# Block-listing stage of the routed experts: scratch layout inside xn, ordering of its DVE steps, and the place of the picked biases

A Trainium2 kernel in raw Bass, reviewed for correctness before it was run.

## The reference

~~~python
import numpy as np
import jax
import jax.numpy as jnp
def _softmax(x, axis=-1):
    return jax.nn.softmax(x, axis=axis)
def _gelu(x):
    return jax.nn.gelu(x, approximate=True)
def _silu(x):
    return jax.nn.silu(x)
def _sigmoid(x):
    return jax.nn.sigmoid(x)
def _layernorm(x, axis=-1, eps=1e-05):
    m = jnp.mean(x, axis=axis, keepdims=True)
    v = jnp.var(x, axis=axis, keepdims=True)
    return (x - m) / jnp.sqrt(v + eps)
def _scatter_add(tgt, idx, src, axis=0):
    return tgt.at[idx].add(src)
def _segment_sum(src, seg, n):
    return jax.ops.segment_sum(src, seg, n)
kernel_name = 'mk_prb_d1_jaxref_r8_8be2cf'
def setup_inputs(seed: int=0):
    np.random.seed(seed)
    _w = jnp.asarray
    def _L0_attn_setup():
        import jax, jax.numpy as jnp
        import numpy as np
        N_EMBD = 128
        N_HEAD = 16
        HEAD_DIM = N_EMBD // N_HEAD
        KV_RANK = 32
        Q_RANK = 64
        ROPE_DIM = 32
        B, T = (2, 256)
        EPS = 1e-06
        def _rope_tables(T, dim):
            inv_freq = 1.0 / 10000.0 ** (np.arange(0, dim, 2, dtype=np.float32) / dim)
            t = np.arange(T, dtype=np.float32)
            freqs = np.outer(t, inv_freq)
            emb = np.concatenate([freqs, freqs], -1)
            return (jnp.asarray(np.cos(emb)), jnp.asarray(np.sin(emb)))
        def _apply_rope(x, cos, sin):
            d2 = x.shape[-1] // 2
            x1, x2 = (x[..., :d2], x[..., d2:])
            rot = jnp.concatenate([-x2, x1], axis=-1)
            return x * cos[None, None, :, :] + rot * sin[None, None, :, :]
        key = jax.random.key(seed)
        ks = jax.random.split(key, 10)
        def w(k, fan_in, fan_out):
            return jax.random.normal(k, (fan_in, fan_out), dtype=jnp.float32) * fan_in ** (-0.5)
        return {'x': jax.random.normal(ks[0], (B, T, N_EMBD), dtype=jnp.float32), 'W_kv': w(ks[1], N_EMBD, KV_RANK), 'g_kv': jnp.ones((KV_RANK,), dtype=jnp.float32), 'W_kdec': w(ks[2], KV_RANK, N_HEAD * HEAD_DIM), 'W_vdec': w(ks[3], KV_RANK, N_HEAD * HEAD_DIM), 'W_q': w(ks[4], N_EMBD, Q_RANK), 'W_qdec': w(ks[5], Q_RANK, N_HEAD * HEAD_DIM), 'W_krope': w(ks[6], N_EMBD, N_HEAD * ROPE_DIM), 'W_qrope': w(ks[7], Q_RANK, N_HEAD * ROPE_DIM), 'W_o': w(ks[8], N_HEAD * HEAD_DIM, N_EMBD)}
    _L0_attn_in = _L0_attn_setup()
    def _L0_ffn_setup():
        import jax, jax.numpy as jnp
        import numpy as np
        B, S, H = (2, 256, 128)
        F = 512
        E = 8
        TOP_K = 2
        SHARED_SCALE = 0.1
        EPS = 1e-09
        def _moe_forward(x3, Wg, W1, b1, W2, b2, Ws1, bs1, Ws2, bs2):
            b, s, h = x3.shape
            x = x3.reshape(-1, h)
            T = x.shape[0]
            logits = x @ Wg
            probs = jax.nn.softmax(logits, axis=-1)
            vals, idx = jax.lax.top_k(probs, TOP_K)
            weights = vals / (jnp.sum(vals, axis=-1, keepdims=True) + EPS)
            cw = jnp.zeros((T, E), dtype=x.dtype).at[jnp.arange(T)[:, None], idx].set(weights)
            hpre = jnp.einsum('th,ehf->tef', x, W1) + b1
            act = jax.nn.silu(hpre)
            y = jnp.einsum('tef,efh->teh', act, W2) + b2
            out = jnp.einsum('te,teh->th', cw, y)
            shared = jax.nn.silu(x @ Ws1 + bs1) @ Ws2 + bs2
            out = out + SHARED_SCALE * shared
            return out.reshape(b, s, h)
        key = jax.random.key(seed)
        ks = jax.random.split(key, 10)
        sc = 0.02
        return {'hidden_states': jax.random.normal(ks[0], (B, S, H), dtype=jnp.float32), 'Wg': jax.random.normal(ks[1], (H, E), dtype=jnp.float32) * sc, 'W1': jax.random.normal(ks[2], (E, H, F), dtype=jnp.float32) * sc, 'b1': jnp.zeros((E, F), dtype=jnp.float32), 'W2': jax.random.normal(ks[3], (E, F, H), dtype=jnp.float32) * sc, 'b2': jnp.zeros((E, H), dtype=jnp.float32), 'Ws1': jax.random.normal(ks[4], (H, F), dtype=jnp.float32) * sc, 'bs1': jnp.zeros((F,), dtype=jnp.float32), 'Ws2': jax.random.normal(ks[5], (F, H), dtype=jnp.float32) * sc, 'bs2': jnp.zeros((H,), dtype=jnp.float32)}
    _L0_ffn_in = _L0_ffn_setup()
    _d = {'L0_attn_x': _L0_attn_in['x'], 'L0_attn_W_kv': _L0_attn_in['W_kv'], 'L0_attn_g_kv': _L0_attn_in['g_kv'], 'L0_attn_W_kdec': _L0_attn_in['W_kdec'], 'L0_attn_W_vdec': _L0_attn_in['W_vdec'], 'L0_attn_W_q': _L0_attn_in['W_q'], 'L0_attn_W_qdec': _L0_attn_in['W_qdec'], 'L0_attn_W_krope': _L0_attn_in['W_krope'], 'L0_attn_W_qrope': _L0_attn_in['W_qrope'], 'L0_attn_W_o': _L0_attn_in['W_o'], 'L0_ffn_Wg': _L0_ffn_in['Wg'], 'L0_ffn_W1': _L0_ffn_in['W1'], 'L0_ffn_b1': _L0_ffn_in['b1'], 'L0_ffn_W2': _L0_ffn_in['W2'], 'L0_ffn_b2': _L0_ffn_in['b2'], 'L0_ffn_Ws1': _L0_ffn_in['Ws1'], 'L0_ffn_bs1': _L0_ffn_in['bs1'], 'L0_ffn_Ws2': _L0_ffn_in['Ws2'], 'L0_ffn_bs2': _L0_ffn_in['bs2']}
    _x0 = _d['L0_attn_x']
    _d['L0_attn_x'] = jax.random.normal(jax.random.fold_in(jax.random.key(seed), 1), (16, 256, 128), dtype=_x0.dtype)
    del _x0
    return _d
def reference(L0_attn_x, L0_attn_W_kv, L0_attn_g_kv, L0_attn_W_kdec, L0_attn_W_vdec, L0_attn_W_q, L0_attn_W_qdec, L0_attn_W_krope, L0_attn_W_qrope, L0_attn_W_o, L0_ffn_Wg, L0_ffn_W1, L0_ffn_b1, L0_ffn_W2, L0_ffn_b2, L0_ffn_Ws1, L0_ffn_bs1, L0_ffn_Ws2, L0_ffn_bs2):
    def _L0_attn_ref(x, W_kv, g_kv, W_kdec, W_vdec, W_q, W_qdec, W_krope, W_qrope, W_o):
        import jax, jax.numpy as jnp
        import numpy as np
        N_EMBD = 128
        N_HEAD = 16
        HEAD_DIM = N_EMBD // N_HEAD
        KV_RANK = 32
        Q_RANK = 64
        ROPE_DIM = 32
        B, T = (2, 256)
        EPS = 1e-06
        def _rope_tables(T, dim):
            inv_freq = 1.0 / 10000.0 ** (np.arange(0, dim, 2, dtype=np.float32) / dim)
            t = np.arange(T, dtype=np.float32)
            freqs = np.outer(t, inv_freq)
            emb = np.concatenate([freqs, freqs], -1)
            return (jnp.asarray(np.cos(emb)), jnp.asarray(np.sin(emb)))
        def _apply_rope(x, cos, sin):
            d2 = x.shape[-1] // 2
            x1, x2 = (x[..., :d2], x[..., d2:])
            rot = jnp.concatenate([-x2, x1], axis=-1)
            return x * cos[None, None, :, :] + rot * sin[None, None, :, :]
        Bx, Tx, C = x.shape
        kv_c = x @ W_kv
        kv_c = kv_c * jax.lax.rsqrt(jnp.mean(kv_c * kv_c, axis=-1, keepdims=True) + EPS) * g_kv
        q_c = x @ W_q
        def heads(y, d):
            return y.reshape(Bx, Tx, N_HEAD, d).transpose(0, 2, 1, 3)
        k_content = heads(kv_c @ W_kdec, HEAD_DIM)
        v = heads(kv_c @ W_vdec, HEAD_DIM)
        q_content = heads(q_c @ W_qdec, HEAD_DIM)
        k_rope = heads(x @ W_krope, ROPE_DIM)
        q_rope = heads(q_c @ W_qrope, ROPE_DIM)
        cos, sin = _rope_tables(Tx, ROPE_DIM)
        q_rope = _apply_rope(q_rope, cos, sin)
        k_rope = _apply_rope(k_rope, cos, sin)
        q = jnp.concatenate([q_content, q_rope], axis=-1)
        k = jnp.concatenate([k_content, k_rope], axis=-1)
        scale = 1.0 / jnp.sqrt(jnp.float32(q.shape[-1]))
        scores = jnp.einsum('bhqd,bhkd->bhqk', q, k) * scale
        causal = jnp.tril(jnp.ones((Tx, Tx), dtype=bool))
        scores = jnp.where(causal[None, None], scores, jnp.float32(-jnp.inf))
        attn = jax.nn.softmax(scores, axis=-1)
        out = jnp.einsum('bhqk,bhkd->bhqd', attn, v)
        out = out.transpose(0, 2, 1, 3).reshape(Bx, Tx, N_HEAD * HEAD_DIM)
        return out @ W_o
    def _L0_ffn_ref(hidden_states, Wg, W1, b1, W2, b2, Ws1, bs1, Ws2, bs2):
        import jax, jax.numpy as jnp
        import numpy as np
        B, S, H = (2, 256, 128)
        F = 512
        E = 8
        TOP_K = 2
        SHARED_SCALE = 0.1
        EPS = 1e-09
        def _moe_forward(x3, Wg, W1, b1, W2, b2, Ws1, bs1, Ws2, bs2):
            b, s, h = x3.shape
            x = x3.reshape(-1, h)
            T = x.shape[0]
            logits = x @ Wg
            probs = jax.nn.softmax(logits, axis=-1)
            vals, idx = jax.lax.top_k(probs, TOP_K)
            weights = vals / (jnp.sum(vals, axis=-1, keepdims=True) + EPS)
            cw = jnp.zeros((T, E), dtype=x.dtype).at[jnp.arange(T)[:, None], idx].set(weights)
            hpre = jnp.einsum('th,ehf->tef', x, W1) + b1
            act = jax.nn.silu(hpre)
            y = jnp.einsum('tef,efh->teh', act, W2) + b2
            out = jnp.einsum('te,teh->th', cw, y)
            shared = jax.nn.silu(x @ Ws1 + bs1) @ Ws2 + bs2
            out = out + SHARED_SCALE * shared
            return out.reshape(b, s, h)
        return _moe_forward(hidden_states, Wg, W1, b1, W2, b2, Ws1, bs1, Ws2, bs2)
    x = L0_attn_x
    xn = _layernorm(x, axis=-1)
    x = x + _L0_attn_ref(xn, L0_attn_W_kv, L0_attn_g_kv, L0_attn_W_kdec, L0_attn_W_vdec, L0_attn_W_q, L0_attn_W_qdec, L0_attn_W_krope, L0_attn_W_qrope, L0_attn_W_o) + _L0_ffn_ref(xn, L0_ffn_Wg, L0_ffn_W1, L0_ffn_b1, L0_ffn_W2, L0_ffn_b2, L0_ffn_Ws1, L0_ffn_bs1, L0_ffn_Ws2, L0_ffn_bs2)
    return x
_drawn_inputs = setup_inputs
def setup_inputs(seed=0):
    import zlib
    import numpy as np
    out = dict(_drawn_inputs(seed))
    spreads = {'L0_attn_g_kv': (1.0, 0.2),
     'L0_ffn_b1': (0.0, 0.504),
     'L0_ffn_b2': (0.0, 0.1),
     'L0_ffn_bs1': (0.0, 0.8),
     'L0_ffn_bs2': (0.0, 0.8)}
    factors = {'L0_ffn_Ws1': 8.0, 'L0_ffn_Ws2': 8.0}
    for name, (base, spread) in spreads.items():
        noise = np.random.default_rng([zlib.crc32(name.encode()), seed]).standard_normal(out[name].shape)
        drawn = base * np.exp(spread * noise) if base else spread * noise
        out[name] = jnp.asarray(drawn.astype(out[name].dtype))
    for name, factor in factors.items():
        out[name] = (out[name] * factor).astype(out[name].dtype)
    return out
~~~

## The kernel before

This version failed with a data race:

~~~text
RaceCondition: Single-core race (core 0)
WRITE(xn) without proper synchronization with prior op READ(xn) which is DVE instruction #1212, but this WRITE is only synchronized with DVE instructions through #1210.
Prior Instruction I-7771 : DVE TensorTensor out=[dt.float32@xn_set+690:[[4096, 128], [1, 736]]] in=[dt.float32@xn_set+506:[[4096, 128], [8, 23], [0, 4], [1, 8]], dt.float32@bias_set:[[45, 128], [0, 23], [1, 4], [4, 8]]] op=AluOpType.mult  update:S[dve_router_steps]++1
Current Instruction I-7772 : DVE TensorTensor out=[dt.float32@xn_set+506:[[4096, 128], [1, 184]]] in=[dt.float32@xn_set+506:[[4096, 128], [1, 184]], dt.float32@bias_set+36:[[45, 128], [0, 23], [1, 8]]] op=AluOpType.mult  update:S[dve_router_steps]++1
~~~

Parts that the change does not touch are left out, as marked.

~~~python
import math
from contextlib import ExitStack
import concourse.bass as bass
from concourse import mybir
F32 = mybir.dt.float32
F32R = mybir.dt.float32r
BF16 = mybir.dt.bfloat16
I32 = mybir.dt.int32
U32 = mybir.dt.uint32
ALU = mybir.AluOpType
ACT = mybir.ActivationFunctionType
AX = mybir.AxisListType
P = 128
B, T, C = 16, 256, 128
NT = T // P
TILES = B * NT
H, DC, DR = 16, 8, 32
D = DC + DR
HD = H * DC
RKV, RQ = 32, 64
E, F = 8, 512
FC = F // P
NE = E + 1
SCALE = float(D) ** -0.5
NEG = -1.0e30
KQ = 3 * D
KK = KQ + 2
GH = H // 2
GW = GH * DC
SMW = RKV + RQ + E
DIAG = P + DC
LN_EPS, RMS_EPS, TOP_EPS = 1e-5, 1e-6, 1e-9
SMALL_STEPS, ROT_STEPS = 13, 2 * (4 + 2)
INIT = 1 + NT * 2 + NT + 4
STEPS = H
SHIFT = 3
PV_LAG = 2
UNITS_AT = {
# ... lines 39 to 45 left out
UNITS = [u for s in sorted(UNITS_AT) for u in UNITS_AT[s]]
MT_STEP = 1
PROJ_AT = {1: ("q", 0), 3: ("q", 1), 5: ("k", 0), 7: ("k", 1)}
ROT_AT = {2: ("q", 0), 4: ("q", 1), 6: ("k", 0), 8: ("k", 1)}
HIGH_AT = {3: ("q", 0), 5: ("q", 1), 6: ("k", 0), 9: ("k", 1)}
XN_STEP, NORM_STEP, XT_STEP, SM_STEP, QK_STEP = 8, 6, 9, 11, 15
BY_DVE = (("t", 0, "q", 0), ("t", 0, "q", 4), ("t", 1, "k", 4), ("t", 1, "q", 4))
INV_STEP = 8
ROUTE_AT = (0, 2, 4, 6, 8, 10, 14)
POS_STEP = 13
WO_STEP = 9
B_UNITS = len(UNITS) + 1
B_FREES = len(UNITS) // 2
PROJ_UNITS = 4 * NT
# ... lines 60 to 69 left out
SLOTS = 4 * P
NB = (2 * TILES * P - E) // SLOTS + E
CHUNKS = TILES // 4
PASSES = ([("s", 0), ("s", 1)] + [("r", i) for i in range(8)] + [("s", 2)] + [("r", i) for i in range(8, 16)] + [("s", 3)]
          + [("r", i) for i in range(16, NB)] + [("s", c) for c in range(4, CHUNKS)])
NP = len(PASSES)
CAP = TILES * P + SLOTS
FULL = 2 * TILES * P // SLOTS
ROWS = E * CAP + (NB - FULL) * SLOTS
FILLS = E + NB - FULL
GT = 8
GROUPS = TILES // GT
SEGS = GROUPS * E
READY = [2 * GT * P * (q + 1) // SLOTS + E - 1 for q in range(GROUPS)]
ADD_AT = {25: 0, 26: 1, 27: 2, 28: 3}
TABLE = 2 * GT * E * E // 2
W_TURN = -2
def at_least(eng, sem, value):
    if isinstance(value, int) and value <= 0:
        return
    eng.wait_ge(sem, value)
def known(b, last=B - 1):
    return not isinstance(b, int) or 0 <= b <= last
class Chain:
    def __init__(self, eng, sem, b, per_batch):
# ... lines 95 to 101 left out
def build(nc, x, W_kv, g_kv, W_kdec, W_vdec, W_q, W_qdec, W_krope, W_qrope, W_o,
# ... lines 103 to 105 left out
    parts_d = nc.dram_tensor("xn_parts", (P, 2, B * T), F32R).ap()
    rows_d = nc.dram_tensor("expert_rows", (ROWS, C), F32).ap()
    outs_d = nc.dram_tensor("expert_outs", (NB * SLOTS, C), F32).ap()
    w_d = nc.dram_tensor("weight_parts", (NE, P, 2, 2 * F), F32R).ap()
    with ExitStack() as ctx:
        def sb(name, shape, dt):
            return ctx.enter_context(nc.sbuf_tensor(name, shape, dt))
        def sem(name):
            return ctx.enter_context(nc.semaphore(name))
        xres = sb("xres", [P, TILES, C], F32)
        lg = sb("lg", [P, TILES, E], F32)
        xn = sb("xn", [P, TILES, C], F32)
        wb1 = [sb(f"wb1_{n}", [P, 2 * F], F32R) for n in range(2)]
        wb2 = [sb(f"wb2_{n}", [P, 2 * F], F32R) for n in range(2)]
        bias = sb("bias", [P, NE * FC + NE], F32)
        wo = sb("wo", [HD, C], F32)
        wsm = sb("wsm", [P, 2 * P], F32R)
# ... lines 123 to 132 left out
        QK = sb("QK", [P, 2, 2, H, T], F32R)
# ... lines 134 to 138 left out
        r = {s: sb(f"rot_{s}", [P, H, D], F32) for s in "qk"}
        t2 = sb("t2", [P, H, DR], F32)
        st6 = sb("st6", [P, NT, 6], F32)
        mv = sb("mv", [P, NT, 2], F32)
        rstd = sb("rstd", [P, NT], F32)
        mhalf = sb("mhalf", [P, NT], F32)
        unit = sb("unit", [P, H], F32)
        pace = sb("pace", [P, 1], F32)
        xhl = sb("xhl", [P, 2, 2, T], F32R)
        smt = sb("smt", [P, NT, SMW], F32)
        sq = sb("sq", [P, NT, RKV], F32)
        ss = sb("ss", [P, NT], F32)
        rs = sb("rs", [P, NT], F32)
        qs = sb("qs", [P, NT, 2, RQ], F32R)
        ks = sb("ks", [P, NT, 3, RKV], F32R)
        qsT = sb("qsT", [2 * RQ, NT, P], F32R)
        ksT = sb("ksT", [3 * RKV, NT, P], F32R)
        mx = sb("mx", [P, 4, H], F32)
        nhl = sb("nhl", [P, NT, 2, H], F32R)
        mT = sb("mT", [2 * H, T], F32R)
        numden = sb("numden", [P, 2, T], F32)
        num, den = numden[:, 0, :], numden[:, 1, :]
        oT = sb("oT", [P, T], F32)
        pr = sb("pr", [P, GT, E], F32)
        rank = sb("rank", [P, GT, E], F32)
        is2 = sb("is2", [P, GT, 2, E], F32)
        picked = sb("picked", [P, GT, E], BF16)
        carry = sb("carry", [P, GROUPS + 1, E], BF16)
        count = sb("count", [P, E], F32)
        rsm = sb("rsm", [P, 3, GT], F32)
        two = sb("two", [P, GT, 2], F32)
        wgt = sb("wgt", [P, TILES, 2], F32)
        place_of = sb("place_of", [P, TILES, 2], U32)
        out_at = sb("out_at", [P, TILES, 2], U32)
        tables = sb("tables", [P, TABLE], F32)
        ebase = sb("ebase", [P, E], F32)
        steps_c = sb("steps_c", [P, E], F32)
        seg_no = sb("seg_no", [P, SEGS + 1], F32)
        expert_no = sb("expert_no", [P, SEGS + 1], F32)
        block_no = seg_no[:, 0:NB]
        fill_row = sb("fill_row", [P, E], I32)
        block_e = sb("block_e", [P, NB], I32)
        block_row = sb("block_row", [P, NB], I32)
        tri8 = sb("tri8", [P, E, E], BF16)
        before = sb("before", [P, P], BF16)
        every = sb("every", [P, P], BF16)
        raw_kr = r["q"][:, :, :].rearrange("p h d -> p (h d)")[:, 0:H * DR]
        raw_qr = r["k"][:, :, :].rearrange("p h d -> p (h d)")[:, 0:H * DR]
        raw_sm = t2[:, :, :].rearrange("p h d -> p (h d)")[:, 0:SMW]
        raw_qd = t2[:, :, :].rearrange("p h d -> p (h d)")[:, P:P + HD]
        raw_kv = t2[0:3 * RKV, :, :].rearrange("p h d -> p (h d)")[:, 2 * P:2 * P + 2 * HD]
        g_rep = sq[0:3 * RKV, 0, 0:1]
        kv_hi = qs[0:3 * RKV, :, :, :].rearrange("p j a r -> p (j a r)")
        braw = numden[0:NE * FC + NE, 0, 0:P]
        w_raw = xn[:, TILES - GT:TILES, :].rearrange("p i c -> p (i c)")
        w_split = (wb1[0], wb2[0])
        cmp_gt, cmp_eq = (tables[:, i * GT * E * E // 2:(i + 1) * GT * E * E // 2].bitcast(BF16)
                          .rearrange("p (i a c) -> p i a c", a=E, c=E) for i in range(2))
        steps_i = oT[:, 0:SEGS + 1].bitcast(I32)
        prod = tables[:, 0:GT * 2 * E].rearrange("p (i k e) -> p i k e", k=2, e=E)
        found = tables[:, GT * 2 * E:GT * 2 * E + SEGS].rearrange("p (q e) -> p q e", e=E)
        work = xn[:, 0:22, :].rearrange("p i c -> p (i c)")
        kept = xn[:, 22:24, :].rearrange("p i c -> p (i c)")
        bsel = kept[:, 0:NB * (FC + 1)].rearrange("p (m c) -> p m c", c=FC + 1)
        zeros = vpad[:, NT * H * P:NT * H * P + P]
        flat = lambda t: t[:, :, :].rearrange("p h d -> p (h d)")
        stk_q = [flat(stk["q", j]) for j in range(NT)]
        stk_k = [flat(stk["k", j]) for j in range(NT)]
        xT = [stk_q[n][:, 0:2 * SLOTS].rearrange("p (a t) -> p a t", a=2) for n in range(2)]
        xb = [flat(r[n])[:, 0:SLOTS].rearrange("p (i c) -> p i c", i=4) for n in "qk"]
        ws1, ws2 = (stk_k[n][:, 0:2 * F] for n in range(2))
        aparts = QK[:, 0, :, :, :].rearrange("p a h t -> p (a h t)")[:, 0:2 * 2 * FC * SLOTS]\
            .rearrange("p (n a c t) -> p n a c t", n=2, a=2, c=FC)
        gy = QK[:, 1, :, :, :].rearrange("p a h t -> p (a h t)").bitcast(F32)\
            .rearrange("p (t k c) -> p t k c", t=TILES, k=2)
        yT = [vpad[:, n * SLOTS:(n + 1) * SLOTS] for n in range(2)]
        act = [vpad[:, (4 + c) * SLOTS:(5 + c) * SLOTS] for c in range(FC)]
        yb = [vpad[:, (2 + n) * SLOTS:(3 + n) * SLOTS].rearrange("p (i c) -> p i c", i=4) for n in range(2)]
        banks = [ctx.enter_context(nc.psum_tensor(f"bank{i}", [P, 512], F32)) for i in range(8)]
        B_PS, ST_PS, PV_PS = banks[2:4], banks[4:6], banks[6:8]
        def diagonal(start):
            return vpad[:, start:start + GH * DIAG].rearrange("p (h c) -> p h c", c=DIAG)[:, :, 0:DC]
        N_X = 4
        XL = TILES // N_X
        s_x = [sem(f"x{n}_loaded") for n in range(N_X)]
        s_wa = sem("attention_weights_loaded")
        s_wr = sem("rope_and_output_weights_loaded")
        s_wb = sem("biases_loaded")
        s_wl = sem("expert_weights_loaded")
        s_whi = sem("expert_weights_high_ready")
        s_wlo = sem("expert_weights_low_ready")
        s_wst = sem("expert_weights_stored")
        s_const = sem("constants_built")
        s_cast = sem("identities_cast")
        s_init = sem("buffers_preset")
        s_wsplit = sem("attention_weights_split")
        s_biasT = sem("biases_turned")
        s_bias = sem("biases_ready")
        s_xn = sem("xn_ready")
        s_var = sem("variance_ready")
        s_rstd = sem("deviation_inverted")
        s_ms = sem("mean_square_ready")
        s_rs = sem("mean_square_inverted")
        s_xh = sem("xn_high_ready")
        s_xl = sem("xn_low_ready")
        s_xst = [sem(f"xn_parts{i}_stored") for i in range(2)]
        s_smh = sem("small_high_read")
        s_small = sem("small_stacks_ready")
        s_smT = sem("small_stacks_turned")
        s_afill = sem("small_bank_filled")
        s_pfill = sem("projection_bank_filled")
        s_pfree = [sem(f"projection_bank{i}_free") for i in range(2)]
        s_bfill = sem("stack_bank_filled")
        s_bfree = [sem(f"stack_bank{i}_free") for i in range(2)]
        s_rot = {s: sem(f"rotated_{s}") for s in "qk"}
        s_v = sem("values_ready")
        s_hi = {s: sem(f"high_{s}_stacked") for s in "qk"}
        s_dup = {s: sem(f"high_{s}_stacked_again") for s in "qk"}
        s_lo = {s: sem(f"low_{s}_stacked") for s in "qk"}
        s_nm = sem("negative_max_ready")
        s_mT = sem("max_rows_ready")
        s_mrow = sem("max_rows_placed")
        s_st = sem("scores_done")
        s_exp = sem("probs_ready")
# ... lines 263 to 282 left out
        s_free = sem("free_rows_listed")
        s_bsel = sem("block_biases_picked")
        s_back = sem("return_places_ready")
        s_sc = [sem(f"rows{q}_scattered") for q in range(GROUPS)]
        s_fill = sem("free_slots_zeroed")
        s_w1 = [sem(f"first_weights{n}_loaded") for n in range(2)]
# ... lines 289 to 309 left out
        WA_LOADS = 4 + 5
        WB_LOADS = 4
# ... lines 312 to 316 left out
        def weights_at(b):
            return b - W_TURN if 0 <= b - W_TURN < NE else None
        def first_of(m):
            kind, i = PASSES[m]
# ... lines 321 to 335 left out
        def _(sp):
# ... lines 337 to 351 left out
            sp.dma_start(braw[0:E * FC, :], b1.rearrange("e (c p) -> (e c) p", p=P)).then_inc(s_wb, 16)
            sp.dma_start(braw[E * FC:NE * FC, :], bs1.rearrange("(c p) -> c p", p=P)).then_inc(s_wb, 16)
            sp.dma_start(braw[NE * FC:NE * FC + E, :], b2).then_inc(s_wb, 16)
            sp.dma_start(braw[NE * FC + E:NE * FC + NE, :], bs2.rearrange("(a h) -> a h", a=1)).then_inc(s_wb, 16)
            def load_raw(e):
                w1_src = W1[e] if e < E else Ws1
# ... lines 358 to 363 left out
            def turn(b, par):
# ... lines 365 to 373 left out
                if e is not None:
                    sp.wait_ge(s_whi, 2 * (e + 1))
                    sp.wait_ge(s_wlo, 2 * (e + 1))
                    for part in range(2):
                        sp.dma_start(w_d[e, :, part, :].bitcast(F32), w_split[part][:, :].bitcast(F32)).then_inc(s_wst, 16)
                    if e + 1 < NE:
                        load_raw(e + 1)
            run_turns(turn)
            for i in range(2):
                sp.wait_ge(s_xst[i], 8 * B)
            sp.wait_ge(s_wst, 2 * 16 * NE)
            sp.wait_ge(s_bfill, B * B_UNITS)
            sp.dma_start(ws1.bitcast(F32), w_d[E, :, 0, :].bitcast(F32)).then_inc(s_ws, 16)
# ... lines 387 to 392 left out
            def load_rows(r):
                if r < NB:
                    row = sp.value_load(block_row[0:1, r:r + 1], min_val=0, max_val=ROWS - SLOTS)
                    sp.dma_start(xb[r % 2], rows_d[bass.ds(row, SLOTS), :].rearrange("(p i) c -> p i c", i=4)).then_inc(s_xb[r % 2], 16)
            def load_weights(r, part):
                if r < NB:
                    e = sp.value_load(block_e[0:1, r:r + 1], min_val=0, max_val=E - 1)
                    src = w_d[bass.ds(e, 1), :, part, :].rearrange("a p c -> (a p) c").bitcast(F32)
# ... lines 401 to 410 left out
            for q in range(GROUPS):
                sp.wait_ge(s_sc[q], 16 * 2 * GT)
            sp.wait_ge(s_tab, 1)
            sp.wait_ge(s_fill, 16 * FILLS)
# ... lines 415 to 453 left out
        def _(pool):
# ... lines 455 to 508 left out
            def turn(b, par):
                for s in range(STEPS):
# ... lines 511 to 526 left out
                    if b - 1 >= 0 and group_at(b - 1) is not None:
# ... lines 528 to 531 left out
                        nc.gpsimd.indirect_dma_start(
                            out=rows_d, out_offset=bass.IndirectOffsetOnAxis(ap=place_of[:, t, k:k + 1], axis=0),
                            in_=xn[:, t, :], in_offset=None).then_inc(s_sc[q], 16)
            run_turns(turn)
            pool.wait_ge(s_pv, H * B)
# ... lines 537 to 546 left out
        def _(sc):
# ... lines 548 to 551 left out
            def turn(b, par):
                for s in range(STEPS):
# ... lines 554 to 567 left out
                    if b == -3 and s == SM_STEP + 2:
                        sc.wait_ge(s_biasT, 1)
                        act_f(bias[:, 0:NE * FC + E], banks[2][:, 0:NE * FC + E], ACT.Copy).then_inc(s_bias, 1)
                        act_f(bias[:, NE * FC + E:], banks[2][:, NE * FC + E:NE * FC + NE], ACT.Copy, scale=0.1)\
                            .then_inc(s_bias, 1)
                    if s == MT_STEP and known(b):
# ... lines 574 to 633 left out
            def bias_of(m, c):
                kind, i = PASSES[m]
                if kind == "r":
                    return bsel[:, i, c:c + 1]
                at = E * FC + c if c < FC else NE * FC + E
                return bias[:, at:at + 1]
            def activate(m):
                if m >= NP:
                    return
                for c in range(FC):
                    sc.wait_ge(s_l1, m * FC + c + 1)
                    at_least(sc, s_alo, (m - 1) * FC + c + 1)
                    act_f(act[c], banks[c][:, :], ACT.Silu, bias=bias_of(m, c)).then_inc(s_act[c], 1)
                    for d in ((), (0,), (1,), ())[c]:
                        if d == 0:
# ... lines 649 to 651 left out
            def add_bias(m):
                sc.wait_ge(s_l2, m + 1)
                at_least(sc, s_tr, m - 1)
                act_f(yT[m % 2], banks[4 + m % 2][:, :], ACT.Identity, scale=1.0 if is_routed(m) else 0.1,
                      bias=bias_of(m, FC)).then_inc(s_yt, 1)
            sc.wait_ge(s_bsel, 1)
            activate(0)
            for m in range(NP):
# ... lines 660 to 665 left out
        def _(dve):
            V = nc.vector
# ... lines 668 to 706 left out
            def normalised(b):
# ... lines 708 to 710 left out
                for j in range(NT):
                    at = slice(i + j, i + j + 1) if isinstance(b, int) else bass.ds(i + j, 1)
                    V.tensor_scalar(xn[:, at, :], xres[:, at, :], mv[:, j, 0:1], rstd[:, j:j + 1],
                                    ALU.subtract, ALU.mult).then_inc(s_xn, 1)
            def small_products(b, steps):
# ... lines 716 to 726 left out
                steps.need()
                steps.add(V.tensor_reduce(ss[:, :], sq[:, :, :], AX.X, ALU.add))
                steps.need()
                V.tensor_scalar(rs[:, :], ss[:, :], 1.0 / RKV, RMS_EPS, ALU.mult, ALU.add).then_inc(s_ms, 1)
# ... lines 731 to 783 left out
            def router(q, part):
# ... lines 785 to 789 left out
                if part == 0:
                    dve.wait_ge(c_a, 4 * (q + 1) * SMALL_STEPS)
                    if q:
                        steps.need()
                        dve.wait_ge(s_idx, q)
                    steps.add(V.tensor_reduce(top, lg[:, ts, :], AX.X, ALU.max))
                    steps.need()
                    V.tensor_tensor(pr[:, :, :], lg[:, ts, :], bc(top), ALU.subtract).then_inc(s_rt, 1)
                elif part == 1:
                    dve.wait_ge(s_exr, q + 1)
                    steps.add(V.tensor_reduce(tot, pr[:, :, :], AX.X, ALU.add))
                    steps.need()
                    steps.add(V.reciprocal(inv, tot))
# ... lines 803 to 805 left out
                elif part == 2:
                    mine = pr[:, :, :].unsqueeze(3).to_broadcast([P, GT, E, E])
                    other = pr[:, :, :].unsqueeze(2).to_broadcast([P, GT, E, E])
                    steps.add(V.tensor_tensor(cmp_gt[:, :, :, :], other, mine, ALU.is_gt))
                    steps.add(V.tensor_tensor(cmp_eq[:, :, :, :], other, mine, ALU.is_equal))
                    steps.need()
                elif part == 3:
                    steps.add(V.tensor_tensor(cmp_eq[:, :, :, :], cmp_eq[:, :, :, :],
                                              tri8[:, :, :].unsqueeze(1).to_broadcast([P, GT, E, E]), ALU.mult))
                    steps.need()
                    steps.add(V.tensor_tensor(cmp_gt[:, :, :, :], cmp_gt[:, :, :, :], cmp_eq[:, :, :, :], ALU.add))
                    steps.need()
                    steps.add(V.tensor_reduce(rank[:, :, :], cmp_gt[:, :, :, :], AX.X, ALU.add))
                    steps.need()
                elif part == 4:
                    for k in range(2):
                        steps.add(V.tensor_scalar(is2[:, :, k, :], rank[:, :, :], float(k), None, ALU.is_equal))
                    at_least(dve, s_pos, q)
                    steps.add(V.tensor_scalar(picked[:, :, :], rank[:, :, :], 2.0, None, ALU.is_lt))
                    steps.need()
                    steps.add(V.tensor_reduce(count[:, :], picked[:, :, :].rearrange("p i e -> p e i"), AX.X, ALU.add))
                    steps.need()
                    V.tensor_tensor(carry[:, q + 1, :], carry[:, q, :], count[:, :], ALU.add).then_inc(s_sel, 1)
                elif part == 5:
                    steps.add(V.tensor_tensor(prod[:, :, :, :], is2[:, :, :, :], twice(pr[:, :, :]), ALU.mult))
                    steps.need()
                    steps.add(V.tensor_reduce(two[:, :, :], prod[:, :, :, :], AX.X, ALU.add))
                    steps.need()
                    steps.add(V.tensor_tensor(tot, two[:, :, 0], two[:, :, 1], ALU.add))
                    steps.need()
                    steps.add(V.tensor_scalar(tot, tot, TOP_EPS, None, ALU.add))
                    steps.need()
                    steps.add(V.reciprocal(inv, tot))
                    steps.need()
                    steps.add(V.tensor_tensor(wgt[:, ts, :], two[:, :, :], inv.unsqueeze(2).to_broadcast([P, GT, 2]), ALU.mult))
                    steps.need()
                else:
                    dve.wait_ge(s_pos, q + 1)
                    if q == GROUPS - 1:
                        steps.add(V.tensor_copy(found, banks[1][:, GT * E:GT * E + SEGS].rearrange("p (q e) -> p q e", e=E)))
                    V.tensor_tensor(rank[:, :, :], banks[1][:, 0:GT * E].rearrange("p (i e) -> p i e", i=GT),
                                    ebase[:, :].unsqueeze(1).to_broadcast([P, GT, E]), ALU.add).then_inc(s_posr, 1)
                    dve.wait_ge(s_posr, q + 1)
                    steps.add(V.tensor_tensor(prod[:, :, :, :], is2[:, :, :, :], twice(rank[:, :, :]), ALU.mult))
                    steps.need()
                    steps.add(V.tensor_reduce(two[:, :, :], prod[:, :, :, :], AX.X, ALU.add))
                    steps.need()
                    V.tensor_copy(place_of[:, ts, :], two[:, :, :]).then_inc(s_idx, 1)
            def list_blocks():
                steps = router_steps
                used = [0]
                def take(*shape):
                    n = math.prod(shape)
                    t = work[:, used[0]:used[0] + n]
                    used[0] += n
                    return t if len(shape) == 1 else t.rearrange("p (a c) -> p a c", c=shape[1]) if len(shape) == 2 else \
                        t.rearrange("p (a c d) -> p a c d", c=shape[1], d=shape[2])
                upto = take(GROUPS + 1, E)
                size, start, end, first = (take(GROUPS, E) for _ in range(4))
                before_q, shift, seg, no, row = take(GROUPS), take(SEGS + 1), take(NB), take(NB), take(NB)
                moved, place, turned, step, limit = take(2 * TILES), take(2 * TILES), take(SEGS), take(SEGS), take(SEGS)
                last, chosen = take(E), take(NB, E)
                at = used[0]
                deep = take(GROUPS, E, E)
                used[0] = at
                sel, val = take(NB, SEGS + 1), take(NB, SEGS + 1)
                flat2 = lambda t: t.rearrange("p a c -> p (a c)")
                by_block = lambda t, w: t.unsqueeze(2).to_broadcast([P, NB, w])
                each = lambda t, w: t.unsqueeze(1).to_broadcast([P, NB, w])
                by_q = lambda t: t.unsqueeze(1).to_broadcast([P, GROUPS, E])
                steps.need()
                dve.wait_ge(s_idx, GROUPS)
                for q in range(GROUPS - 1):
                    dve.wait_ge(s_sc[q], 16 * 2 * GT)
                steps.add(V.memset(upto[:, 0, :], 0.0))
                steps.add(V.memset(shift[:, SEGS:SEGS + 1], float(E * CAP - FULL * SLOTS)))
                steps.add(V.tensor_tensor(deep, found.unsqueeze(3).to_broadcast([P, GROUPS, E, E]),
                                          steps_c[:, :].unsqueeze(1).unsqueeze(1).to_broadcast([P, GROUPS, E, E]), ALU.is_gt))
                steps.add(V.tensor_tensor(last, found[:, GROUPS - 1, :], ebase[:, :], ALU.add))
                steps.add(V.tensor_copy(place, place_of[:, :, :].rearrange("p t k -> p (t k)")))
                steps.need()
                steps.add(V.tensor_reduce(upto[:, 1:GROUPS + 1, :], deep, AX.X, ALU.add))
                V.tensor_copy(fill_row[:, :], last).then_inc(s_free, 1)
                steps.need()
                steps.add(V.tensor_tensor(size, upto[:, 1:GROUPS + 1, :], upto[:, 0:GROUPS, :], ALU.subtract))
                steps.add(V.tensor_reduce(before_q, upto[:, 0:GROUPS, :], AX.X, ALU.add))
                steps.need()
                steps.add(V.tensor_tensor(deep, tri8[:, :, :].unsqueeze(1).to_broadcast([P, GROUPS, E, E]),
                                          size.unsqueeze(2).to_broadcast([P, GROUPS, E, E]), ALU.mult))
                steps.need()
                steps.add(V.tensor_reduce(start, deep, AX.X, ALU.add))
                steps.need()
                steps.add(V.tensor_tensor(start, start, before_q.unsqueeze(2).to_broadcast([P, GROUPS, E]), ALU.add))
                steps.need()
                steps.add(V.tensor_tensor(end, start, size, ALU.add))
                steps.add(V.tensor_tensor(first, upto[:, 0:GROUPS, :], start, ALU.subtract))
                steps.need()
                steps.add(V.scalar_tensor_tensor(out=shift[:, 0:SEGS].rearrange("p (q e) -> p q e", e=E), in0=first,
                                                 scalar=float(SLOTS), in1=by_q(ebase[:, :]), op0=ALU.mult, op1=ALU.add))
                steps.add(V.tensor_tensor(sel[:, :, 0:SEGS], by_block(block_no, SEGS), each(flat2(end), SEGS), ALU.is_ge))
                steps.need()
                steps.add(V.tensor_reduce(seg, sel[:, :, 0:SEGS], AX.X, ALU.add))
                steps.need()
                steps.add(V.tensor_tensor(sel, by_block(seg, SEGS + 1), each(seg_no[:, :], SEGS + 1), ALU.is_equal))
                steps.need()
                steps.add(V.tensor_tensor(val, sel, each(expert_no[:, :], SEGS + 1), ALU.mult))
                steps.add(V.tensor_tensor(sel, sel, each(shift, SEGS + 1), ALU.mult))
                steps.need()
                steps.add(V.tensor_reduce(no, val, AX.X, ALU.add))
                steps.add(V.tensor_reduce(row, sel, AX.X, ALU.add))
                steps.need()
                steps.add(V.tensor_copy(block_e[:, :], no))
                steps.add(V.scalar_tensor_tensor(out=row, in0=block_no, scalar=float(SLOTS), in1=row, op0=ALU.mult, op1=ALU.add))
                steps.add(V.tensor_tensor(chosen, by_block(no, E), each(seg_no[:, 0:E], E), ALU.is_equal))
                steps.need()
                V.tensor_copy(block_row[:, :], row).then_inc(s_tab, 1)
                used[0] = at
                parts = take(NB, FC, E)
                steps.add(V.tensor_tensor(parts, chosen.unsqueeze(2).to_broadcast([P, NB, FC, E]),
                                          bias[:, 0:E * FC].rearrange("p (e c) -> p c e", c=FC).unsqueeze(1)
                                          .to_broadcast([P, NB, FC, E]), ALU.mult))
                steps.add(V.tensor_tensor(chosen, chosen, each(bias[:, NE * FC:NE * FC + E], E), ALU.mult))
                steps.need()
                steps.add(V.tensor_reduce(bsel[:, :, 0:FC], parts, AX.X, ALU.add))
                V.tensor_reduce(bsel[:, :, FC:FC + 1], chosen.unsqueeze(2), AX.X, ALU.add).then_inc(s_bsel, 1)
                by_e = lambda t: t.rearrange("p q e -> p e q")
                steps.add(V.tensor_copy(turned.rearrange("p (e q) -> p e q", q=GROUPS),
                                        by_e(shift[:, 0:SEGS].rearrange("p (q e) -> p q e", e=E))))
                steps.add(V.scalar_tensor_tensor(out=limit.rearrange("p (e q) -> p e q", q=GROUPS), in0=by_e(upto[:, 0:GROUPS, :]),
                                                 scalar=float(SLOTS), in1=ebase[:, :].unsqueeze(2).to_broadcast([P, E, GROUPS]),
                                                 op0=ALU.mult, op1=ALU.add))
                steps.need()
                steps.add(V.tensor_scalar(step[:, 0:1], turned[:, 0:1], -1.0, None, ALU.mult))
                steps.add(V.tensor_tensor(step[:, 1:SEGS], turned[:, 0:SEGS - 1], turned[:, 1:SEGS], ALU.subtract))
                used[0] = at
                passed = take(2 * TILES, SEGS)
                over = lambda t: t.unsqueeze(1).to_broadcast([P, 2 * TILES, SEGS])
                steps.need()
                steps.add(V.tensor_tensor(passed, place.unsqueeze(2).to_broadcast([P, 2 * TILES, SEGS]), over(limit), ALU.is_ge))
                steps.need()
                steps.add(V.tensor_tensor(passed, passed, over(step), ALU.mult))
                steps.need()
                steps.add(V.tensor_reduce(moved, passed, AX.X, ALU.add))
                steps.need()
                steps.add(V.tensor_tensor(moved, moved, place, ALU.add))
                steps.need()
                V.tensor_copy(out_at[:, :, :].rearrange("p t k -> p (t k)"), moved).then_inc(s_back, 1)
            def turn(b, par):
                small = Chain(dve, c_a, b + 3, SMALL_STEPS)
                rot = Chain(dve, c_r, b + 2, ROT_STEPS)
                for s in range(STEPS):
                    if known(b - 1) and s == INV_STEP:
                        dve.wait_ge(s_ev, 4 * b)
                        V.reciprocal(den, den).then_inc(c_c, 1)
                        dve.wait_ge(c_c, b)
                        at_least(dve, s_wo, b - 1)
                        V.tensor_tensor(oT[:, :], num, den, ALU.mult).then_inc(s_oT, 1)
                    if known(b - 1) and s == WO_STEP + 1:
                        dve.wait_ge(s_wo, b)
                        at = slice((b - 1) * NT, b * NT) if isinstance(b, int) else bass.ds((b - 1) * NT, NT)
                        V.tensor_tensor(xres[:, at, :], PV_PS[1][:, 0:T].rearrange("p (j c) -> p j c", j=NT),
                                        xres[:, at, :], ALU.add).then_inc(s_acc, 1)
                    if known(b + 2) and s in ROT_AT:
                        rotate(b + 2, *ROT_AT[s], rot)
                    if known(b + 1):
                        for what in UNITS_AT.get(s, ()):
                            if by_dve(what):
                                place_stack(b + 1, what, (par + 1) % 2)
                        for what in UNITS_AT.get(s, ()):
                            if what[0] == "t":
                                continue
                            h, bank = what[1], bank_of(what)
                            dve.wait_ge(s_bfill, (b + 1) * B_UNITS + units_until(what))
                            ps = B_PS[bank]
                            V.tensor_reduce(mx[:, 0:3, h], ps[:, 0:3 * P].rearrange("p (a c) -> p a c", a=3),
                                            AX.X, ALU.max).then_inc(s_bfree[bank], 1)
                        if s == max(UNITS_AT):
                            for i in range(2):
                                dve.wait_ge(s_bfree[i], (b + 2) * B_FREES)
                            V.tensor_tensor(mx[:, 3, :], mx[:, 0, :], mx[:, 1, :], ALU.max).then_inc(c_b, 1)
                            dve.wait_ge(c_b, b + 2)
                            at_least(dve, s_bfill, (b + 1) * B_UNITS)
                            V.tensor_scalar(nhl[:, :, 0, :], mx[:, 2:4, :], -1.0, None, ALU.mult).then_inc(c_n, 1)
                            dve.wait_ge(c_n, b + 2)
                            V.scalar_tensor_tensor(out=nhl[:, :, 1, :], in0=mx[:, 2:4, :], scalar=-1.0,
                                                   in1=nhl[:, :, 0, :], op0=ALU.mult, op1=ALU.subtract).then_inc(s_nm, 1)
# ... lines 992 to 1072 left out
        def _(pe):
# ... lines 1074 to 1119 left out
            def scores_for_max(b, what, par):
                h, u, bank = what[1], UNITS.index(what), bank_of(what)
                ps = B_PS[bank]
                q, k = QK[0:KQ, par, 0, h, :], QK[0:KQ, par, 1, h, :]
                last = max((("t", j, side, h // 4 * 4) for j in range(NT) for side in "qk"), key=UNITS.index)
                for i in range(2):
                    n = max(u // 2 if i == bank else 0, uses_until(last, i) if h % 4 == 0 else 0)
                    if n:
                        pe.wait_ge(s_bfree[i], b * B_FREES + n)
# ... lines 1129 to 1174 left out
            def turn(b, par):
                for s in range(STEPS):
# ... lines 1177 to 1179 left out
                    if b == -3 and s == SM_STEP + 2:
                        pe.wait_ge(s_wb, 16 * WB_LOADS)
                        nc.tensor.transpose(banks[2][:, 0:NE * FC + NE], braw, ident[0:NE * FC + NE, 0:NE * FC + NE])\
                            .then_inc(s_biasT, 1)
                    if s == MT_STEP and known(b):
# ... lines 1185 to 1197 left out
                    if known(b + 3):
                        if s == XT_STEP:
                            pe.wait_ge(s_xn, NT * (b + 4))
                            at_least(pe, s_pfree[0], 4 * (b + 3))
                            for j in range(NT):
                                ins = nc.tensor.transpose(banks[0][:, j * P:(j + 1) * P], xn[:, (b + 3) * NT + j, :], ident[:, :])
                            ins.then_inc(s_afill, 1)
                        if s == SM_STEP:
# ... lines 1206 to 1299 left out
_INS = ['L0_attn_x', 'L0_attn_W_kv', 'L0_attn_g_kv', 'L0_attn_W_kdec', 'L0_attn_W_vdec', 'L0_attn_W_q',
# ... lines 1301 to 1307 left out
def kernel(**inputs):
# ... lines 1309 to 1313 left out
    for name in _INS:
        a = np.ascontiguousarray(inputs[name])
        arrays[f"in_{name}"] = a
        args.append(nc.dram_tensor(f"in_{name}", a.shape, mybir.dt.from_np(a.dtype), kind="ExternalInput").ap())
    table = rope_table(np)
    arrays["in_rope"] = table
    args.append(nc.dram_tensor("in_rope", table.shape, F32, kind="ExternalInput").ap())
    args.append(nc.dram_tensor("out", (B, T, C), F32, kind="ExternalOutput").ap())
# ... lines 1322 to 1325 left out
~~~

## The change

The block-listing stage turns per-expert token counts into a table of 512-row blocks, picks each block's biases and computes where each token's result will come back, using dead tiles of `xn` as scratch. The change gives the second-layer bias product its own scratch tile `second`, so that `chosen` is no longer overwritten while `parts` is being formed from it. It also separates the two products taken from `sel` with a wait. The scratch area grows to 24 tiles, the kept biases move to tiles 24 and 25, and DVE waits for the last group's scatter before writing them.

~~~diff
--- before.py
+++ after.py
@@ -196,10 +196,10 @@
                           .rearrange("p (i a c) -> p i a c", a=E, c=E) for i in range(2))
         steps_i = oT[:, 0:SEGS + 1].bitcast(I32)
         prod = tables[:, 0:GT * 2 * E].rearrange("p (i k e) -> p i k e", k=2, e=E)
         found = tables[:, GT * 2 * E:GT * 2 * E + SEGS].rearrange("p (q e) -> p q e", e=E)
-        work = xn[:, 0:22, :].rearrange("p i c -> p (i c)")
-        kept = xn[:, 22:24, :].rearrange("p i c -> p (i c)")
+        work = xn[:, 0:24, :].rearrange("p i c -> p (i c)")
+        kept = xn[:, 24:26, :].rearrange("p i c -> p (i c)")
         bsel = kept[:, 0:NB * (FC + 1)].rearrange("p (m c) -> p m c", c=FC + 1)
         zeros = vpad[:, NT * H * P:NT * H * P + P]
         flat = lambda t: t[:, :, :].rearrange("p h d -> p (h d)")
         stk_q = [flat(stk["q", j]) for j in range(NT)]
@@ -863,9 +863,9 @@
                 upto = take(GROUPS + 1, E)
                 size, start, end, first = (take(GROUPS, E) for _ in range(4))
                 before_q, shift, seg, no, row = take(GROUPS), take(SEGS + 1), take(NB), take(NB), take(NB)
                 moved, place, turned, step, limit = take(2 * TILES), take(2 * TILES), take(SEGS), take(SEGS), take(SEGS)
-                last, chosen = take(E), take(NB, E)
+                last, chosen, second = take(E), take(NB, E), take(NB, E)
                 at = used[0]
                 deep = take(GROUPS, E, E)
                 used[0] = at
                 sel, val = take(NB, SEGS + 1), take(NB, SEGS + 1)
@@ -908,8 +908,9 @@
                 steps.need()
                 steps.add(V.tensor_tensor(sel, by_block(seg, SEGS + 1), each(seg_no[:, :], SEGS + 1), ALU.is_equal))
                 steps.need()
                 steps.add(V.tensor_tensor(val, sel, each(expert_no[:, :], SEGS + 1), ALU.mult))
+                steps.need()
                 steps.add(V.tensor_tensor(sel, sel, each(shift, SEGS + 1), ALU.mult))
                 steps.need()
                 steps.add(V.tensor_reduce(no, val, AX.X, ALU.add))
                 steps.add(V.tensor_reduce(row, sel, AX.X, ALU.add))
@@ -923,12 +924,13 @@
                 parts = take(NB, FC, E)
                 steps.add(V.tensor_tensor(parts, chosen.unsqueeze(2).to_broadcast([P, NB, FC, E]),
                                           bias[:, 0:E * FC].rearrange("p (e c) -> p c e", c=FC).unsqueeze(1)
                                           .to_broadcast([P, NB, FC, E]), ALU.mult))
-                steps.add(V.tensor_tensor(chosen, chosen, each(bias[:, NE * FC:NE * FC + E], E), ALU.mult))
-                steps.need()
+                steps.add(V.tensor_tensor(second, chosen, each(bias[:, NE * FC:NE * FC + E], E), ALU.mult))
+                steps.need()
+                dve.wait_ge(s_sc[GROUPS - 1], 16 * 2 * GT)
                 steps.add(V.tensor_reduce(bsel[:, :, 0:FC], parts, AX.X, ALU.add))
-                V.tensor_reduce(bsel[:, :, FC:FC + 1], chosen.unsqueeze(2), AX.X, ALU.add).then_inc(s_bsel, 1)
+                V.tensor_reduce(bsel[:, :, FC:FC + 1], second.unsqueeze(2), AX.X, ALU.add).then_inc(s_bsel, 1)
                 by_e = lambda t: t.rearrange("p q e -> p e q")
                 steps.add(V.tensor_copy(turned.rearrange("p (e q) -> p e q", q=GROUPS),
                                         by_e(shift[:, 0:SEGS].rearrange("p (q e) -> p q e", e=E))))
                 steps.add(V.scalar_tensor_tensor(out=limit.rearrange("p (e q) -> p e q", q=GROUPS), in0=by_e(upto[:, 0:GROUPS, :]),
~~~

## The check

The check is the build for the chip, then a run in the instruction-level simulator with its race detector on. The run must end, and the outputs must be finite and agree with the reference within bounds. The ways it can end:

A. it passes
B. a data race: two accesses to the same memory (SBUF, PSUM or DRAM) that nothing orders, a PSUM bank conflict among them
C. a semaphore race: a wait that different increments can meet, or an increment or clear that is not ordered with a wait and can change what the wait sees
D. deadlock or hang: instructions wait on each other for ever, whether the build finds the cycle, the simulator stops, or the run times out
E. NaN or inf turns up in an output or on the way
F. wrong values: finite, but they differ from the reference by more than the check allows
G. a read of memory that was never written or still holds another tile's data, or an access out of bounds
H. the build refuses the kernel: no space, an operand or instruction that the hardware rules do not allow, or a check of the builder such as low-precision accumulation
I. the chip stops the program with an error

## The review, before the run

**The reported race.** The failing write was `chosen` in place, one instruction after `parts` read it through a broadcast. The product now goes to `second`, so both instructions only read `chosen`. `steps.need()` then covers both before the reductions read `parts` and `second`. The similar pair on `sel` is separated: `val` is formed, `steps.need()` waits, then `sel` is overwritten.

**Scratch size.**
- `last` ends at float 506, `chosen` at 690 and `second` at 874, so `at` is 874.
- `deep` ends at 1130, `sel` at 1633, `val` at 2392 and `parts` at 1610.
- `passed` takes 64 × 32 = 2048 and ends at 2922. The old area held 2816; the new `work` holds 24 × 128 = 3072.
- `bsel` needs 23 × 5 = 115 of the 256 floats in `kept`.

**Scratch against the scatters.** `work` covers tiles 0 to 23, which are groups 0 to 2. The loop `for q in range(GROUPS - 1)` waits for exactly those. `kept` is in tiles 24 and 25, read by group 3's scatters. The new `dve.wait_ge(s_sc[GROUPS - 1], 16 * 2 * GT)` stands before the first `bsel` write. Each group issues 8 × 2 DMAs of 16, so 256 is the full count and no partial count can satisfy it.

**Other users of tiles 24 and 25.** `w_raw` aliases them, but `weights_at` gives weights only in turns -2 to 6. `normalised` fills batch 12's tiles in turn 9, and PE transposes them in that turn. All of this is long before list time. No later visible alias uses `xn`. ACT reads `bsel` after `sc.wait_ge(s_bsel, 1)`, which fires on the later of the two reductions. The race message's "through #1210" shows that completion on one engine is taken in order.

**Remaining DVE steps.**
- `parts` reuses `sel` space after `sel`'s last reduction has been waited for.
- `passed` overwrites `parts` after two `need()` calls that follow the reduction.
- `step` is written in two disjoint pieces.
- The in-place updates of `passed` and `moved` each follow a `need()`.
- The two `bsel` reductions write interleaved but disjoint columns, as the two `is2` writes do without trouble.
- The number of `steps.add` calls is unchanged, so chain counts hold.

**Deadlock.** The new wait needs Pool to have issued group 3's scatters. They depend on `s_idx`, which `list_blocks` has already waited for, and on Pool's turn work. SP's zero fills depend on `s_free`, given earlier in the list. A cycle would need `list_blocks` to run early in the turn in which Pool scatters group 3, with Pool waiting there on later DVE work. The call site is not shown. A call after that turn is safe, and the late position of the wait suits that.

**Values.**
- `upto` counts ceil(found/512) if `steps_c` holds multiples of 512. `shift` is `first`·512 + `ebase`, so row = 512·r + `shift`.
- Unused blocks start at `E * CAP`, since at least 16 blocks are always used. Block 22 ends at `ROWS`.
- The return place telescopes `step` over limits ordered by expert, then group. Empty segments have equal limits and the last one wins, which is correct.
- `second` uses bias columns 36 to 43, which are b2; the reduction over E gives one value per block. Numbers stay far below 2^24, so fp32 is exact.

**Uninitialised reads and build.** `second` is written in full before it is read. No SBUF is added and all views but `work` keep earlier shapes.

The place that deserves the least trust is the new `s_sc[GROUPS - 1]` wait in DVE's stream, because its call site is hidden. Next come the expert passes behind it, which the previous run stopped short of.

Chances: A 62%, B 15%, C 3%, D 7%, E 1%, F 6%, G 4%, H 1%, I 1%.

Forecast: A.

## The result

The version passed the check.

## Why

**The race of the earlier run.** Its message names a read at `xn_set+506` with pattern `[8, 23], [0, 4], [1, 8]` and then a write of 184 floats at the same place. By the `take` calls, float 506 is `chosen` (23 × 8), and 690 was `parts`. So the reader formed `parts`, and the writer was the in-place product on `chosen`. The write was synchronised only through #1210, while the read was #1212.

The product now goes to `second`, floats 690 to 873, so both instructions only read `chosen`. The following `steps.need()` orders both products before the two reductions.

**Scratch size.** `second` moves `at` from 690 to 874. The largest user, `passed`, takes 64 × 32 = 2048 floats and now ends at 2922. The old area held 22 × 128 = 2816, and the old end of 2738 fitted. The new area holds 3072.

If `work` had grown while `kept` stayed at tile 22, `passed` would have covered floats 2816 to 2921. Those are 106 of the 115 floats of `bsel`, which ACT reads for every routed pass after `sc.wait_ge(s_bsel, 1)`. That would give a race or wrong biases (not run).

**The new place of `bsel`.** Tiles 24 and 25 belong to group 3, because a group is 8 tiles. Pool's scatters read them with `in_=xn[:, t, :]`. The loop `for q in range(GROUPS - 1)` covers only groups 0 to 2, which are tiles 0 to 23 and exactly the new `work`.

What orders the `bsel` writes is `dve.wait_ge(s_sc[GROUPS - 1], 16 * 2 * GT)`. Eight tiles with two DMAs of 16 each make 256, so the wait asks for the whole count. Without it, or with it placed after the first reduction, nothing in the lines shown would keep DVE from writing bytes that a scatter may still be reading (not run).

**Reuse of the scratch.** `parts` at 874 to 1609 lies over `sel`, whose last reduction is followed by `steps.need()`. `passed` lies over `parts`, whose reduction is a counted step with two `need()` calls after it. `bsel` lies outside `work`.

**Progress.** The new wait stands after `s_free` and `s_tab` have been given and before `s_bsel`. Group 3's scatters need `s_idx`, which `list_blocks` has already waited for. The call site of `list_blocks` is left out, so the lines alone do not exclude a cycle with Pool. The run does, since it ended.

**Numbers.** `second` multiplies by bias columns 36 to 43, which are b2. The reduction over E then picks one value, as before. The earlier run stopped inside `list_blocks`, so the expert passes after it are shown correct only by this run.

**Not settled.** The `val` and `sel` products resemble the faulty pair: one reads `sel`, and the next writes it in place. The reads differ: `val` reads each element of `sel` once, in the order of the write, while `parts` reads each row of `chosen` four times, the `[0, 4]` in the message. The `sel` products stand earlier in the code, yet the earlier run reported the later pair. Whether that difference is the reason is not shown, and neither is whether the added `steps.need()` there was required. No run left out a single part of the change.

## On a chip

No chip run is shown. ACT's wait on `s_bsel` is raised only by the second `bsel` reduction, so it also relies on the first having landed; the simulator accepted this. The VectorE page of the Trainium skill, "VectorE: DVE Perf Modes", measures stale reads between consecutive DVE instructions that have no semaphore between them, but nothing shown measures this cross-engine case.

## The review in hindsight

The forecast was right. Besides the removal of the reported race, a step that mattered was to recount the scratch after `second` was added: `passed` ends at 2922, and the old area held 2816. The review then tied the enlarged `work` to groups 0 to 2 and the moved `kept` to group 3's scatters, which the new wait covers with the full count of 256.

One omission is small. The review calls the `sel` products "The similar pair" and lists the added wait there under the reported race. The message of the earlier run names only the later pair, which should have been said: the two pairs look alike, but `parts` reads through a repeat and `val` does not.

The doubt about the new wait in DVE's stream was fair, because the call site of `list_blocks` is left out. Only the run closed it.

## What to carry to other kernels

When an in-place product is given its own buffer to remove a race, recount every later allocation from the same scratch area, because everything taken after it moves. When a kept result moves to another part of a shared tensor, list the DMAs and engine instructions that may still read or write the new place, and check that the first write is ordered after each of them, for DMAs by a wait for their whole count. The Trainium skill, page "DMA: Bandwidth & Descriptors", says that only the full count shows a DMA is finished.
